# A change to a kernel

A Trainium2 kernel in raw Bass. Each change is traced through the code before it is run; then its result is given, and at the end why.

## The inputs

From the reference program:

~~~python
kernel_name = 'mk_seq_preln_d1_jaxref_r8_e69fda'
_drawn_inputs = setup_inputs
def setup_inputs(seed: int=0):
    np.random.seed(seed)
    _w = jnp.asarray
    def _L0_attn_setup():
        import jax, jax.numpy as jnp
        import numpy as np
        B, S, D_IN, D_OUT = (4, 256, 256, 256)
        key = jax.random.key(seed)
        k1, k2, k3, k4 = jax.random.split(key, 4)
        x = jax.random.normal(k1, (B, S, D_IN), dtype=jnp.float32)
        scale = 1.0 / np.sqrt(D_IN)
        Wq = jax.random.normal(k2, (D_IN, D_OUT), dtype=jnp.float32) * scale
        Wk = jax.random.normal(k3, (D_IN, D_OUT), dtype=jnp.float32) * scale
        Wv = jax.random.normal(k4, (D_IN, D_OUT), dtype=jnp.float32) * scale
        return {'x': x, 'Wq': Wq, 'Wk': Wk, 'Wv': Wv}
    _L0_attn_in = _L0_attn_setup()
    def _L0_ffn_setup():
        import jax, jax.numpy as jnp
        import numpy as np
        B, S, H = (4, 128, 256)
        E = 16
        K = 2
        I = 128
        N_SHARED = 2
        I_SHARED = I * N_SHARED
        RATIO = 0.1
        EPS = 1e-09
        def _swiglu(x, wg, wu, wd):
            return jax.nn.silu(x @ wg) * (x @ wu) @ wd
        key = jax.random.key(seed)
        ks = jax.random.split(key, 9)
        scale = 0.02
        x = jax.random.normal(ks[0], (B, S, H), dtype=jnp.float32)
        centroids = jax.random.normal(ks[1], (E, H), dtype=jnp.float32)
        gate_bias = jnp.zeros((E,), dtype=jnp.float32)
        wg_s = jax.random.normal(ks[2], (H, I_SHARED), dtype=jnp.float32) * scale
        wu_s = jax.random.normal(ks[3], (H, I_SHARED), dtype=jnp.float32) * scale
        wd_s = jax.random.normal(ks[4], (I_SHARED, H), dtype=jnp.float32) * scale
        wg = jax.random.normal(ks[5], (E, H, I), dtype=jnp.float32) * scale
        wu = jax.random.normal(ks[6], (E, H, I), dtype=jnp.float32) * scale
        wd = jax.random.normal(ks[7], (E, I, H), dtype=jnp.float32) * scale
        return {'x': x, 'centroids': centroids, 'gate_bias': gate_bias, 'wg_s': wg_s, 'wu_s': wu_s, 'wd_s': wd_s, 'wg': wg, 'wu': wu, 'wd': wd}
    _L0_ffn_in = _L0_ffn_setup()
    _d = {'L0_attn_x': _L0_attn_in['x'], 'L0_attn_Wq': _L0_attn_in['Wq'], 'L0_attn_Wk': _L0_attn_in['Wk'], 'L0_attn_Wv': _L0_attn_in['Wv'], 'L0_ffn_centroids': _L0_ffn_in['centroids'], 'L0_ffn_gate_bias': _L0_ffn_in['gate_bias'], 'L0_ffn_wg_s': _L0_ffn_in['wg_s'], 'L0_ffn_wu_s': _L0_ffn_in['wu_s'], 'L0_ffn_wd_s': _L0_ffn_in['wd_s'], 'L0_ffn_wg': _L0_ffn_in['wg'], 'L0_ffn_wu': _L0_ffn_in['wu'], 'L0_ffn_wd': _L0_ffn_in['wd']}
    _x0 = _d['L0_attn_x']
    _d['L0_attn_x'] = jax.random.normal(jax.random.fold_in(jax.random.key(seed), 1), (4, 512, 256), dtype=_x0.dtype)
    del _x0
    return _d
def setup_inputs(seed=0):
    import zlib
    import numpy as np
    out = dict(_drawn_inputs(seed))
    spreads = {'L0_ffn_gate_bias': (0.0, 0.8)}
    factors = {'L0_ffn_centroids': 8.0,
     'L0_ffn_wg_s': 8.0,
     'L0_ffn_wu_s': 8.0,
     'L0_ffn_wd_s': 8.0,
     'L0_ffn_wg': 6.837,
     'L0_ffn_wu': 6.769,
     'L0_ffn_wd': 6.769}
    for name, (base, spread) in spreads.items():
        noise = np.random.default_rng([zlib.crc32(name.encode()), seed]).standard_normal(out[name].shape)
        drawn = base * np.exp(spread * noise) if base else spread * noise
        out[name] = jnp.asarray(drawn.astype(out[name].dtype))
    for name, factor in factors.items():
        out[name] = (out[name] * factor).astype(out[name].dtype)
    return out
~~~

## The kernel

This version passes the check below. Parts that the changes do not touch are left out, as marked.

~~~python
from contextlib import ExitStack
import concourse.bass as bass
from concourse import mybir
P = 128
ALU = mybir.AluOpType
ACT = mybir.ActivationFunctionType
AX = mybir.AxisListType.X
F32 = mybir.dt.float32
F32R = mybir.dt.float32r
BF16 = mybir.dt.bfloat16
U32 = mybir.dt.uint32
I32 = mybir.dt.int32
# ... lines 13 to 15 left out
SHARED_RATIO = 0.1
MASKED = -1e30
RING = 8
ID_BITS = 4
IDS = 4
def block_causal_attention_and_moe(
    nc: bass.Bass, x, Wq, Wk, Wv, centroids, gate_bias, wg_s, wu_s, wd_s, wg, wu, wd, out
):
    B, S, D = x.shape
    E, _, I = wg.shape
    TILES = B * S // P
    BT = S // P
    KC = D // P
    HALVES = wg_s.shape[1] // I
    assert D == 256 and I == P and BT == 4 and E == 16 and HALVES == 2
    SCALE = float(D) ** -0.5
    EXPERT_TILES = 2 * TILES + E
    ROUTED = EXPERT_TILES - 1
    WORDS = EXPERT_TILES // IDS
    LIST_TILES = TILES + 1
    LIST_ROWS = LIST_TILES * P
    ROW = D + 2
    WE = KC * 2 * I + D
    CT = 2
# ... lines 40 to 45 stand in the diff
        def sb(name, shape, dt=F32):
            return ctx.enter_context(nc.sbuf_tensor(name, shape, dt))
        def sem(name):
            return ctx.enter_context(nc.semaphore(name))
# ... lines 50 to 54 left out
        w_hi = sb("w_hi", [P, E + HALVES, WE], F32R)
        w_lo = sb("w_lo", [P, E + HALVES, WE], F32R)
        w_raw = sb("w_raw", [P, 2, WE])
        ident = sb("ident", [P, P])
        ident_b = sb("ident_b", [P, P], BF16)
# ... lines 60 to 69 stand in the diff
        veps1 = sb("veps1", [P, TILES])
        rstd1 = sb("rstd1", [P, TILES])
        stats2 = sb("stats2", [P, BT, 6])
# ... lines 73 to 80 left out
        en = sb("en", [P, BT, E])
# ... lines 82 to 86 left out
        ones_e = sb("ones_e", [P, E])
# ... lines 88 to 109 left out
        slot_u = sb("slot_u", [P, 2, BT], U32)
# ... lines 111 to 134 stand in the diff
        ends = sb("ends", [P, E])
# ... lines 136 to 142 left out
        spread = sb("spread", [P, 2 * EXPERT_TILES + WORDS])
# ... lines 144 to 160 stand in the diff
        ld_w = [sem(f"ld_w{k}") for k in range(2)]
# ... lines 162 to 169 left out
        ln1_done = sem("ln1_done")
# ... lines 171 to 174 left out
        pe_xT = sem("pe_xT"); a_xT = sem("a_xT"); d_xT = sem("d_xT")
        pe_qT = sem("pe_qT"); a_qT = sem("a_qT"); d_qT = sem("d_qT")
        pe_v = sem("pe_v"); a_v = sem("a_v"); d_v = sem("d_v")
        pe_s = sem("pe_s"); d_max = sem("d_max"); d_nbias = sem("d_nbias"); a_exp = sem("a_exp")
        pe_pT = sem("pe_pT"); a_pT = sem("a_pT"); d_pT = sem("d_pT")
        pe_o = sem("pe_o"); d_rinv = sem("d_rinv"); d_o = sem("d_o")
        pe_x2T = sem("pe_x2T"); a_x2T = sem("a_x2T"); d_x2T = sem("d_x2T")
        pe_logit_T = sem("pe_logit_T"); a_logit_T = sem("a_logit_T"); pe_logit = sem("pe_logit"); d_logit = sem("d_logit"); a_en = sem("a_en")
# ... lines 183 to 186 left out
        hot_done = sem("hot_done"); ranks = sem("ranks"); ranks_read = sem("ranks_read")
        slots_done = sem("slots_done"); weights_done = sem("weights_done")
# ... lines 189 to 194 stand in the diff
        pe_t = sem("pe_t"); a_t = sem("a_t"); d_t = sem("d_t"); d_dest = sem("d_dest")
# ... lines 196 to 199 left out
        ld_both = [sem(f"ld_both{k}") for k in range(4)]
        f_part = sem("f_part"); f_done = sem("f_done")
        stored = sem("stored")
        x_v = x.rearrange("b (t p) d -> b p t d", p=P)
        both_v = expert_out.rearrange("(n t p c) d -> n p t c d", n=CHUNKS, p=P, c=2)
        out_chunks = out.rearrange("b (n t p) d -> (b n) p t d", t=CT, p=P)
        def need(eng, s, v):
            if v > 0:
                eng.wait_ge(s, v)
# ... lines 209 to 219 left out
        def split3(pe, acc, hi, lo, rhi, rlo, first, last):
# ... lines 221 to 226 stand in the diff
        def _(sp):
            sp.dma_start(res[:, 0:BT, :], x_v[0]).then_inc(ld_x[0], 16)
            for n, w in enumerate((Wq, Wk)):
                sp.dma_start(wqk_raw[:, n], w.rearrange("(c p) n -> p c n", p=P)).then_inc(ld_wqk, 16)
# ... lines 231 to 236 left out
            for k in range(HALVES):
                for half, w in enumerate((wg_s, wu_s)):
                    sp.dma_start(gate_up(k, half), w[:, k * I:(k + 1) * I].rearrange("(c p) i -> p c i", p=P)).then_inc(ld_w[k], 16)
                sp.dma_start(w_raw[:, k, KC * 2 * I:WE], wd_s[k * I:(k + 1) * I, :]).then_inc(ld_w[k], 16)
            sp.dma_start(bias_all[:], gate_bias.rearrange("(a e) -> a e", a=1).broadcast_to([P, E])).then_inc(ld_bias, 16)
# ... lines 242 to 253 stand in the diff
                sp.dma_start(ring[:, j % RING, :], expert_rows[bass.ds(row, P), :]).then_inc(ld_t[j % RING], 16)
# ... lines 255 to 260 stand in the diff
            for j in range(RING, ROUTED):
                row = first_row(j)
                sp.wait_ge(d_dest, 2 * (j - RING + 1))
                sp.wait_ge(pe_t, j - RING + 1)
                load_tile(j, row)
            for k in range(RING):
                sp.wait_ge(sc_y[k], 16 * len(range(k, ROUTED, RING)))
# ... lines 268 to 274 stand in the diff
            g = nc.gpsimd
# ... lines 276 to 315 left out
            def rsqrt(nth, tiles, mean_var, plus_eps, rs, mv_ready, added, ready):
                n = tiles.stop - tiles.start
                pool.wait_ge(mv_ready, nth + 1)
                g.tensor_scalar(plus_eps[:, tiles], mean_var[:, tiles, 1], LN_EPS, None, ALU.add).then_inc(added, 1)
                pool.wait_ge(added, nth + 1)
                g.tensor_tensor(rs[:, tiles], plus_eps[:, tiles], minus_half[:, 0:n], ALU.pow).then_inc(ready, 1)
            def weights_lo(s, e, k):
# ... lines 323 to 333 stand in the diff
                g.tensor_copy(rows[:, :, :, D].bitcast(U32), result_row[:]).then_inc(rows_named, 1)
# ... lines 335 to 345 stand in the diff
            def free_rows(b):
# ... lines 347 to 349 left out
            for nth, tiles in enumerate(STAT_TILES):
                rsqrt(nth, slice(tiles.start, tiles.stop), mv1, veps1, rstd1, ln1_mv, ln1_ve, ln1_rstd)
            for n in range(HALVES):
# ... lines 353 to 376 stand in the diff
                g.indirect_dma_start(expert_out, bass.IndirectOffsetOnAxis(dest[:, k:k + 1], 0),
                                     y_sb[:, k, :], None, bounds_check=RESULTS - 1, oob_is_err=False).then_inc(sc_y[k], 16)
        @block.scalar
        def _(act):
            a = nc.scalar
            def weights_hi(s, e, k, nth):
                act.wait_ge(ld_w[k], 48 * (nth + 1))
                a.activation(w_hi[:, e, :], w_raw[:, k, :], ACT.Copy).then_inc(w_hi_done, 1)
            def transposed(b, made, mine, hi, at, freed, freed_at, chunks=range(KC)):
                need(act, freed, freed_at)
                for c in chunks:
                    act.wait_ge(made, KC * b + c + 1)
                    a.activation(hi[:, c, :], bank[:, at + c, :], ACT.Copy).then_inc(mine, 1)
            def copy_logits(b, at=4):
                act.wait_ge(pe_logit_T, b + 1)
                a.activation(logit_T, bank[0:E, at, :], ACT.Copy).then_inc(a_logit_T, 1)
            def gates(b):
                act.wait_ge(d_logit, b + 1)
                a.activation(en[:], logit[:], ACT.Exp, scale=-1.0).then_inc(a_en, 1)
            def copy_rows(b):
                act.wait_ge(filled, 16)
                act.wait_ge(rows_free, b + 1)
# ... lines 399 to 412 stand in the diff
                    act.wait_ge(pe_v, 2 * b + n + 1)
                    a.activation(v_hi[:, 2 * n:2 * n + 2, :].rearrange("p t d -> p (t d)"), bank[:, n, :],
                                 ACT.Copy).then_inc(a_v, 1)
                for m in range(KC):
# ... lines 417 to 423 stand in the diff
                    need(act, pe_pT, BT * b + max(n - 1, 0))
                    a.activation(probs[:, n % 2, 0:cols], bank[:, 6 + n % 2, 0:cols], ACT.Exp, bias=nbias[:, i:i + 1],
                                 scale=SCALE, accum_out=rsum[:, i:i + 1]).then_inc(a_exp, 1)
                def probsT(n):
                    cols = (BT - n) * P
                    act.wait_ge(pe_pT, BT * b + n + 1)
                    need(act, pe_o, BT * b + max(n - 1, 0))
                    a.activation(pT_hi[:, n % 2, 0:cols], bank[:, n % 2, 0:cols], ACT.Copy).then_inc(a_pT, 1)
                exps(0)
# ... lines 433 to 455 stand in the diff
                    copy_rows(b - 1)
                weights_hi(HALVES + BT * b + 3, BT * b + 3, 1, 2 * b + 2)
            act.wait_ge(ld_wv, 16)
            a.activation(wv_hi[:], wv_raw, ACT.Copy).then_inc(wv_done, 1)
# ... lines 460 to 466 left out
            a.activation(cen_hi[:], bank[:, 3, 0:KC * E].rearrange("p (c e) -> p c e", c=KC),
                         ACT.Copy).then_inc(cen_hi_done, 1)
# ... lines 469 to 480 stand in the diff
            def silu(j):
                act.wait_ge(pe_gu, j + 1)
                a.activation(sg[:, j % 2, :], bank[:, 2 + j % 2, 0:I], ACT.Silu).then_inc(a_silu, 1)
# ... lines 484 to 496 left out
        def _(dve):
# ... lines 498 to 507 left out
            def normalized_input(b):
                dve.wait_ge(ln1_rstd, 1 if b == 0 else len(STAT_TILES))
                need(dve, pe_xT, KC * b)
                for t in range(BT):
                    at = BT * b + t
                    v.tensor_scalar(xn[:, t, :], res_tile(b, t), mv1[:, at:at + 1, 0], rstd1[:, at:at + 1],
                                    ALU.subtract, ALU.mult).then_inc(ln1_done, 1)
# ... lines 515 to 524 left out
            def sub(dst, src, hi):
                return v.tensor_tensor(dst, src, hi.bitcast(F32), ALU.subtract)
            def transposed(b, his, mine, lo, hi, at, freed, freed_at, chunks=range(KC)):
                need(dve, freed, freed_at)
                for c in chunks:
                    dve.wait_ge(his, KC * b + c + 1)
                    sub(lo[:, c, :], bank[:, at + c, :], hi[:, c, :]).then_inc(mine, 1)
# ... lines 532 to 556 left out
            def choose(b):
# ... lines 558 to 574 left out
            def take_ranks(b, at=5):
                dve.wait_ge(ranks, b + 1)
                v.tensor_tensor(pos[:], bank[:, at, 0:BT * E].rearrange("p (t e) -> p t e", t=BT),
                                list_at[:].unsqueeze(1).broadcast_to([P, BT, E]), ALU.add).then_inc(ranks_read, 1)
# ... lines 579 to 593 left out
            def count_in(b):
# ... lines 595 to 610 stand in the diff
                v.tensor_scalar(logit[:], bank[:, at, 0:BT * E].rearrange("p (t e) -> p t e", t=BT),
                                LEAST_LOGIT, None, ALU.max).then_inc(d_logit, 1)
            def batch(b, first, last):
# ... lines 614 to 620 left out
                for m in range(KC):
# ... lines 622 to 628 stand in the diff
                    v.reduce_max(smax[:, i:i + 1], bank[:, 6 + n % 2, 0:(i + 1) * P], AX).then_inc(d_max, 1)
                    dve.wait_ge(d_max, BT * b + n + 1)
                    v.tensor_scalar(nbias[:, i:i + 1], smax[:, i:i + 1], -SCALE, None, ALU.mult).then_inc(d_nbias, 1)
                def probsT(n):
                    cols = (BT - n) * P
                    dve.wait_ge(a_pT, BT * b + n + 1)
                    need(dve, pe_o, BT * b + max(n - 1, 0))
                    sub(pT_lo[:, n % 2, 0:cols], bank[:, n % 2, 0:cols], pT_hi[:, n % 2, 0:cols]).then_inc(d_pT, 1)
                def attended(n):
                    i = BT - 1 - n
                    dve.wait_ge(a_exp, BT * b + n + 1)
                    v.reciprocal(rinv[:, i:i + 1], rsum[:, i:i + 1]).then_inc(d_rinv, 1)
                    dve.wait_ge(d_rinv, BT * b + n + 1)
                    dve.wait_ge(pe_o, BT * b + n + 1)
                    r = res_tile(b, i)
                    v.scalar_tensor_tensor(out=r, in0=bank[:, 2 + n % 2, 0:D], scalar=rinv[:, i:i + 1], in1=r,
                                           op0=ALU.mult, op1=ALU.add).then_inc(d_o, 1)
                def attended_stats(n):
                    dve.wait_ge(d_o, BT * b + n + 1)
# ... lines 648 to 681 stand in the diff
                attended(3)
                attended_stats(3)
                batch_stats(b)
# ... lines 685 to 696 stand in the diff
            take_ranks(B - 1, 3)
            place(B - 1)
# ... lines 699 to 711 stand in the diff
            step(v.tensor_tensor_scan(ends[:], ones_e[:], tiles_f[:], 0.0, ALU.mult, ALU.add))
# ... lines 713 to 726 left out
            own_tile = ident[:, 0:EXPERT_TILES]
            v.tensor_scalar(spread[:, 0:EXPERT_TILES], own_tile, tile_end[:, 0:1], None, ALU.mult).then_inc(spread_done, 1)
# ... lines 729 to 741 stand in the diff
                dve.wait_ge(a_t, j + 1)
                sub(gT_lo[:, j % 4, :], bank[:, j % 2, 0:D], gT_hi[:, j % 4, :]).then_inc(d_t, 1)
# ... lines 744 to 749 left out
            def hidden_lo(j):
                dve.wait_ge(a_hT, j + 1)
                sub(hT_lo[:, j % 2, :], bank[:, 4 + j % 2, 0:P], hT_hi[:, j % 2, :]).then_inc(d_hT, 1)
            pipelined([(2, tile_lo_and_gate), (0, hidden), (-1, hidden_lo)])
# ... lines 754 to 762 stand in the diff
                for t in range(BT):
                    ins = pe.transpose(bank[:, to, t * P:(t + 1) * P], src[:, t, c * P:(c + 1) * P], ident[:])
                ins.then_inc(made, 1)
# ... lines 766 to 787 left out
            def logits_T(b, to=4):
                pe.wait_ge(d_x2T, KC * (b + 1))
                for c in range(KC):
                    ins = split3(pe, bank[0:E, to, :], cen_hi[:, c, :], cen_lo[:, c, :], x2T_hi[:, c, :], x2T_lo[:, c, :],
                                 c == 0, c == KC - 1)
                ins.then_inc(pe_logit_T, 1)
            def logits(b, to=5):
                pe.wait_ge(a_logit_T, b + 1)
# ... lines 796 to 824 stand in the diff
                    pe.matmul(ranked[:, (t + 1) * E:].rearrange("p (t e) -> p t e", e=E), ones_b[:],
                              hot_b[:, t:t + 1, :].broadcast_to([P, BT - t, E]), start=False, stop=False)
                pe.matmul(ranked.rearrange("p (t e) -> p t e", e=E), ones_b[:],
                          hot_sum[:].unsqueeze(1).broadcast_to([P, BT + 1, E]), start=False, stop=True).then_inc(ranks, 1)
            def batch(b, first, last):
                pe.wait_ge(d_xT, KC * (b + 1))
                need(pe, d_pT, BT * b)
                for n in range(2):
                    for t in (2 * n, 2 * n + 1):
                        for c in range(KC):
                            at = slice(t * P, (t + 1) * P)
# ... lines 836 to 842 left out
                for m in range(KC):
                    for c in range(KC):
                        at = slice(m * P, (m + 1) * P)
                        ins = split3(pe, bank[:, 2 + m, :], a_hi[:, c, at], a_lo[:, c, at], xT_hi[:, c, :], xT_lo[:, c, :],
                                     c == 0, c == KC - 1)
# ... lines 848 to 853 stand in the diff
                    i = BT - 1 - n
                    need(pe, a_exp, BT * b + max(n - 1, 0))
                    s = bank[:, 6 + n % 2, :]
                    cols = max((i + 1) * P, 2 * P)
                    at = slice(i * P, (i + 1) * P)
# ... lines 859 to 862 left out
                def probsT(n):
                    pe.wait_ge(a_exp, BT * b + n + 1)
                    if n > 1:
                        pe.wait_ge(d_pT, BT * b + n - 1)
                    for kb in range(BT - n):
                        at = slice(kb * P, (kb + 1) * P)
                        ins = pe.transpose(bank[:, n % 2, at], probs[:, n % 2, at], ident[:])
                    ins.then_inc(pe_pT, 1)
                def attend(n):
# ... lines 872 to 874 left out
                    for kb in range(BT - n):
                        at = slice(kb * P, (kb + 1) * P)
# ... lines 877 to 881 left out
                if not first:
                    logits_T(b - 1)
                scores(1)
# ... lines 885 to 947 stand in the diff
                pe.wait_ge(d_t, j + 1)
            def routed_gate_up(j):
                for c in range(KC):
                    at = slice(c * P, (c + 1) * P)
# ... lines 952 to 957 left out
            def await_hidden(j):
# ... lines 959 to 964 stand in the diff
                split3(pe, bank[:, 6 + j % 2, 0:D], hT_hi[:, j % 2, :], hT_lo[:, j % 2, :], rhi, rlo, True, True)\
                    .then_inc(pe_y, 1)
# ... lines 967 to 977 stand in the diff
# ... lines 978 to 997 left out
~~~

## The check

Each version is built for the chip and then run in the instruction-level simulator with its race detector on. The run must end, and the outputs must be finite and agree with the reference within bounds. A version can fail by a data race, a semaphore race, a deadlock, NaN or inf, wrong values, a read of memory that it has not written, or a refusal by the build. The simulator fills memory that was never written with NaN and refuses most reads of bytes that still belong to an earlier tile.

## Change 1, to the kernel above

~~~diff
--- before.py
+++ after.py
@@ -40,6 +40,7 @@
     CHUNKS = TILES // CT
     RESULTS = 2 * TILES * P
     expert_rows = nc.dram_tensor("expert_rows", (E * LIST_ROWS, ROW), F32, kind="Internal").ap()
+    x2T_kept = nc.dram_tensor("x2T_kept", (B - 1, P, 2 * KC * S), F32, kind="Internal").ap()
     expert_out = nc.dram_tensor("expert_out", (RESULTS, D), F32, kind="Internal").ap()
     ctx = ExitStack()
     with ctx:
@@ -60,10 +61,6 @@
         mask_b = sb("mask_b", [P, P], BF16)
         before_b = sb("before_b", [P, P], BF16)
         ones_b = sb("ones_b", [P, P], BF16)
-        a_hi = sb("a_hi", [P, KC, D], F32R)
-        a_lo = sb("a_lo", [P, KC, D], F32R)
-        wv_hi = sb("wv_hi", [P, KC, D], F32R)
-        wv_lo = sb("wv_lo", [P, KC, D], F32R)
         cen_hi = sb("cen_hi", [P, KC, E], F32R)
         cen_lo = sb("cen_lo", [P, KC, E], F32R)
         mv1 = sb("mv1", [P, TILES, 2])
@@ -111,24 +108,28 @@
         with ExitStack() as attention:
             def asb(name, shape, dt=F32):
                 return attention.enter_context(nc.sbuf_tensor(name, shape, dt))
+            a_hi = asb("a_hi", [P, KC, D], F32R)
+            a_lo = asb("a_lo", [P, KC, D], F32R)
+            wv_hi = asb("wv_hi", [P, KC, D], F32R)
+            wv_lo = asb("wv_lo", [P, KC, D], F32R)
             xn = asb("xn", [P, BT, D])
             x2 = asb("x2", [P, BT, D])
             probs = asb("probs", [P, 2, S])
             wqkT = x2[:].rearrange("p (w c) n -> p w c n", w=2)
-            xT_hi = asb("xT_hi", [P, KC, S], F32R)
-            xT_lo = asb("xT_lo", [P, KC, S], F32R)
-            qT_hi = asb("qT_hi", [P, KC, S], F32R)
-            qT_lo = asb("qT_lo", [P, KC, S], F32R)
-            v_hi = asb("v_hi", [P, BT, D], F32R)
-            v_lo = asb("v_lo", [P, BT, D], F32R)
-            pT_hi = asb("pT_hi", [P, 2, S], F32R)
-            pT_lo = asb("pT_lo", [P, 2, S], F32R)
-            x2T_hi, x2T_lo = pT_hi, pT_lo
+            qT = asb("qT", [P, 2, KC, S], F32R)
+            xT = asb("xT", [P, 2, KC, S], F32R)
+            v_both = asb("v_both", [P, 2, BT, D], F32R)
+            x2T = asb("x2T", [P, 2, KC, S], F32R)
+            pT = asb("pT", [P, 2, 2, S], F32R)
+            qT_hi, qT_lo = qT[:, 0], qT[:, 1]
+            xT_hi, xT_lo = xT[:, 0], xT[:, 1]
+            v_hi, v_lo = v_both[:, 0], v_both[:, 1]
+            x2T_hi, x2T_lo = x2T[:, 0], x2T[:, 1]
+            pT_hi, pT_lo = pT[:, 0], pT[:, 1]
             logit_T = xn[0:E, 0:2, :].rearrange("p t d -> p (t d)")
-            hs_hi = asb("hs_hi", [P, HALVES, S], F32R)
-            hs_lo = asb("hs_lo", [P, HALVES, S], F32R)
-            hs = asb("hs", [P, HALVES, S])
+            hs = probs
             wqk_raw = probs[:].rearrange("p w (c n) -> p w c n", c=KC)
+            back = [qT, xT, v_both[:].rearrange("p h t d -> p h (t d)").rearrange("p h (c s) -> p h c s", c=KC), x2T]
         cnt = sb("cnt", [P, E])
         cnt_i = sb("cnt_i", [P, E], I32)
         tiles_f = sb("tiles_f", [P, E])
@@ -144,17 +145,21 @@
         repeated = sb("repeated", [P, EXPERT_TILES], U32)
         tile_at = sb("tile_at", [1, EXPERT_TILES], U32)
         word = sb("word", [1, WORDS], U32)
+        sg = sb("sg", [P, 2, I])
+        h = sb("h", [P, 2, I])
+        hT_hi = sb("hT_hi", [P, 2, P], F32R)
+        hT_lo = sb("hT_lo", [P, 2, P], F32R)
+        hs_odd = sb("hs_odd", [P, 2, HALVES, S], F32R)
+        hs_parts = [(pT_hi, pT_lo), (hs_odd[:, 0], hs_odd[:, 1])]
+        both_a = sb("both_a", [P, 2, CT, 2, D])
         ring = sb("ring", [P, RING, ROW])
         dest = sb("dest", [P, RING], U32)
         gate = sb("gate", [P, RING])
         gT_hi = sb("gT_hi", [P, 4, D], F32R)
         gT_lo = sb("gT_lo", [P, 4, D], F32R)
-        sg = sb("sg", [P, 2, I])
-        h = sb("h", [P, 2, I])
-        hT_hi = sb("hT_hi", [P, 2, P], F32R)
-        hT_lo = sb("hT_lo", [P, 2, P], F32R)
         y_sb = sb("y_sb", [P, RING, D])
-        both = sb("both", [P, 4, CT, 2, D])
+        both_b = sb("both_b", [P, 2, CT, 2, D])
+        both = [both_a[:, 0], both_a[:, 1], both_b[:, 0], both_b[:, 1]]
         bank = ctx.enter_context(nc.psum_tensor("bank", [P, 8, 512], F32))
         ld_wqk = sem("ld_wqk"); ld_wv = sem("ld_wv"); ld_cen = sem("ld_cen"); ld_bias = sem("ld_bias")
         ld_x = [sem(f"ld_x{b}") for b in range(B)]
@@ -189,6 +194,7 @@
         spread_done = sem("spread_done"); table_sums = sem("table_sums")
         repeats_done = sem("repeats_done"); tiles_done = sem("tiles_done"); words_done = sem("words_done")
         sent = sem("sent")
+        kept = sem("kept"); x2T_back = [sem(f"x2T_back{b}") for b in range(B - 1)]
         pe_g = sem("pe_g"); pe_u = sem("pe_u"); a_gs = sem("a_gs"); d_hs = sem("d_hs")
         a_hs = sem("a_hs"); hs_split = sem("hs_split"); pe_down = sem("pe_down"); d_shared = sem("d_shared")
         ld_t = [sem(f"ld_t{k}") for k in range(RING)]
@@ -221,6 +227,7 @@
             pe.matmul(acc, lo, rhi, start=first, stop=False)
             pe.matmul(acc, hi, rlo, start=False, stop=False)
             return pe.matmul(acc, hi, rhi, start=False, stop=last)
+        DOWN = [6, 2, 6, 4]
         STAT_TILES = [range(0, BT), range(BT, TILES - BT), range(TILES - BT, TILES)]
         block = ctx.enter_context(nc.Block())
         @block.sync
@@ -242,12 +249,25 @@
             sp.wait_ge(consts, 1)
             sp.dma_start(expert_rows.rearrange("(e l p) r -> l p e r", e=E, p=P)[0],
                          padding.unsqueeze(1).broadcast_to([P, E, ROW])).then_inc(filled, 16)
+            def flat(four):
+                return four.rearrange("p h c s -> p (h c s)").bitcast(F32)
+            def keep_x2T(b):
+                sp.wait_ge(d_x2T, KC * (b + 1))
+                sp.dma_start(x2T_kept[b], flat(x2T[:])).then_inc(kept, 16)
             for e in range(E):
                 k = e % 2
+                if e > BT and e % BT == 2:
+                    keep_x2T(e // BT - 1)
                 sp.wait_ge(w_lo_done, e + HALVES - 1)
                 for half, w in enumerate((wg, wu)):
                     sp.dma_start(gate_up(k, half), w[e].rearrange("(c p) i -> p c i", p=P)).then_inc(ld_w[k], 16)
                 sp.dma_start(w_raw[:, k, KC * 2 * I:WE], wd[e]).then_inc(ld_w[k], 16)
+            sp.wait_ge(kept, 16 * (B - 1))
+            sp.wait_ge(pe_s, BT * B)
+            for b in range(B - 1):
+                if b == 2:
+                    sp.wait_ge(pe_o, BT * B)
+                sp.dma_start(flat(back[b][:]), x2T_kept[b]).then_inc(x2T_back[b], 16)
             def first_row(j):
                 return sp.value_load(tile_at[0:1, j:j + 1], min_val=0, max_val=E * LIST_ROWS - P)
             def load_tile(j, row):
@@ -255,6 +275,7 @@
             sp.wait_ge(tiles_done, 1)
             first_rows = [first_row(j) for j in range(RING)]
             sp.wait_ge(filled, 16)
+            sp.wait_ge(pe_u, HALVES * 2)
             sp.wait_ge(sent, 16 * 2 * TILES)
             for j in range(RING):
                 load_tile(j, first_rows[j])
@@ -268,7 +289,7 @@
             for n in range(CHUNKS):
                 if n >= 4:
                     sp.wait_ge(f_done, n - 3)
-                sp.dma_start(both[:, n % 4], both_v[n]).then_inc(ld_both[n % 4], 16)
+                sp.dma_start(both[n % 4], both_v[n]).then_inc(ld_both[n % 4], 16)
             sp.wait_ge(stored, 16 * CHUNKS)
         @block.gpsimd
         def _(pool):
@@ -323,11 +344,6 @@
                 pool.wait_ge(w_hi_done, s + 1)
                 g.tensor_tensor(w_lo[:, e, :], w_raw[:, k, :], w_hi[:, e, :].bitcast(F32),
                                 ALU.subtract).then_inc(w_lo_done, 1)
-            def shared_lo(b):
-                for half in range(HALVES):
-                    pool.wait_ge(a_hs, HALVES * b + half + 1)
-                    g.tensor_tensor(hs_lo[:, half, :], hs[:, half, :], hs_hi[:, half, :].bitcast(F32),
-                                    ALU.subtract).then_inc(hs_split, 1)
             def name_rows(b):
                 pool.wait_ge(filled, 16)
                 pool.wait_ge(weights_done, b + 1)
@@ -335,11 +351,11 @@
                 g.tensor_copy(rows[:, :, :, D + 1], weight[:]).then_inc(rows_named, 1)
                 pool.wait_ge(rows_named, 3 * b + 2)
                 g.tensor_scalar(result_row[:], result_row[:], float(2 * BT * P), None, ALU.add).then_inc(rows_named, 1)
-            def send_rows(b):
+            def send_rows(b, *choices):
                 pool.wait_ge(rows_named, 3 * b + 3)
                 pool.wait_ge(rows_copied, 2 * (b + 1))
                 pool.wait_ge(slots_done, b + 1)
-                for c in range(2):
+                for c in choices:
                     for t in range(BT):
                         g.indirect_dma_start(expert_rows, bass.IndirectOffsetOnAxis(slot_u[:, c, t:t + 1], 0),
                                              rows[:, c, t, :], None).then_inc(sent, 16)
@@ -353,24 +369,23 @@
                 weights_lo(n, E + n, n)
             table_consts()
             def batch(b, first, last):
-                weights_lo(HALVES + BT * b, BT * b, 0)
-                if not first:
-                    shared_lo(b - 1)
-                for n in range(1, BT - 1):
+                for n in range(BT - 1):
                     weights_lo(HALVES + BT * b + n, BT * b + n, n % 2)
                 if not first:
                     name_rows(b - 1)
+                if last:
+                    send_rows(b - 1, 0)
                 rsqrt(b, slice(0, BT), mv2, veps2, rstd2, ln2_mv, ln2_ve, ln2_rstd)
                 if last:
-                    send_rows(b - 1)
+                    send_rows(b - 1, 1)
                 weights_lo(HALVES + BT * b + BT - 1, BT * b + BT - 1, (BT - 1) % 2)
                 if not first and not last:
-                    send_rows(b - 1)
+                    send_rows(b - 1, 0, 1)
                 if not first:
                     free_rows(b - 1)
             over_batches(batch)
             name_rows(B - 1)
-            send_rows(B - 1)
+            send_rows(B - 1, 0, 1)
             for j in range(ROUTED):
                 k = j % RING
                 pool.wait_ge(a_y, j + 1)
@@ -399,14 +414,14 @@
                 act.wait_ge(ln2_done, BT * (b + 1))
                 for c in range(2):
                     a.activation(rows[:, c, :, 0:D], x2[:], ACT.Copy).then_inc(rows_copied, 1)
-            def shared_silu(b):
-                for half in range(HALVES):
-                    act.wait_ge(pe_g, HALVES * b + half + 1)
-                    a.activation(hs[:, half, :], bank[:, half, :], ACT.Silu).then_inc(a_gs, 1)
-            def shared_hi(b):
-                for half in range(HALVES):
-                    act.wait_ge(d_hs, HALVES * b + half + 1)
-                    a.activation(hs_hi[:, half, :], hs[:, half, :], ACT.Copy).then_inc(a_hs, 1)
+            def shared_silu(b, half):
+                act.wait_ge(pe_g, HALVES * b + half + 1)
+                need(act, hs_split, HALVES * (b - 1) + half + 1)
+                a.activation(hs[:, half, :], bank[:, half, :], ACT.Silu).then_inc(a_gs, 1)
+            def shared_hi(b, half):
+                act.wait_ge(d_hs, HALVES * b + half + 1)
+                need(act, pe_down, 2 * (b - 1))
+                a.activation(hs_parts[b % 2][0][:, half, :], hs[:, half, :], ACT.Copy).then_inc(a_hs, 1)
             def batch(b, first, last):
                 need(act, pe_o, BT * b)
                 for n in range(2):
@@ -417,7 +432,8 @@
                     act.wait_ge(pe_qT, KC * b + m + 1)
                     a.activation(qT_hi[:, m, :], bank[:, 2 + m, :], ACT.Copy).then_inc(a_qT, 1)
                 if not first:
-                    transposed(b - 1, pe_x2T, a_x2T, x2T_hi, 4, pe_o, BT * b)
+                    need(act, kept, 16 * (b - 1))
+                    transposed(b - 1, pe_x2T, a_x2T, x2T_hi, 4, pe_logit_T, b - 1)
                 def exps(n):
                     i, cols = BT - 1 - n, (BT - n) * P
                     act.wait_ge(d_nbias, BT * b + n + 1)
@@ -433,23 +449,19 @@
                 if not first:
                     copy_logits(b - 1)
                 exps(1)
+                probsT(0)
                 if not first:
                     gates(b - 1)
+                exps(2)
+                probsT(1)
                 weights_hi(HALVES + BT * b, BT * b, 0, 2 * b + 1)
-                if not first:
-                    shared_silu(b - 1)
-                probsT(0)
-                exps(2)
+                exps(3)
+                probsT(2)
                 weights_hi(HALVES + BT * b + 1, BT * b + 1, 1, 2 * b + 1)
-                if not first:
-                    shared_hi(b - 1)
-                probsT(1)
-                exps(3)
-                weights_hi(HALVES + BT * b + 2, BT * b + 2, 0, 2 * b + 2)
-                probsT(2)
                 if not last:
                     transposed(b + 1, pe_xT, a_xT, xT_hi, 6, pe_s, BT * (b + 1), [0])
                 probsT(3)
+                weights_hi(HALVES + BT * b + 2, BT * b + 2, 0, 2 * b + 2)
                 if not last:
                     transposed(b + 1, pe_xT, a_xT, xT_hi, 6, pe_s, BT * (b + 1), [1])
                 if not first:
@@ -469,12 +481,25 @@
             for n in range(HALVES):
                 weights_hi(n, E + n, n, 0)
             over_batches(batch)
-            transposed(B - 1, pe_x2T, a_x2T, x2T_hi, 6, pe_o, BT * B)
-            copy_logits(B - 1, 2)
-            gates(B - 1)
-            shared_silu(B - 1)
-            copy_rows(B - 1)
-            shared_hi(B - 1)
+            last = B - 1
+            shared_silu(0, 0)
+            shared_silu(0, 1)
+            act.wait_ge(kept, 16 * last)
+            transposed(last, pe_x2T, a_x2T, x2T_hi, 6, pe_logit_T, last)
+            a.activation(en[:, 0, 0:1], ident[:, 0:1], ACT.Exp)
+            shared_hi(0, 0)
+            copy_logits(last, 2)
+            shared_hi(0, 1)
+            gates(last)
+            copy_rows(last)
+            for half in range(HALVES):
+                shared_silu(1, half)
+            for b in range(1, B):
+                for half in range(HALVES):
+                    shared_hi(b, half)
+                if b < last:
+                    for half in range(HALVES):
+                        shared_silu(b + 1, half)
             def tile_hi(j):
                 act.wait_ge(pe_t, j + 1)
                 a.activation(gT_hi[:, j % 4, :], bank[:, j % 2, 0:D], ACT.Copy).then_inc(a_t, 1)
@@ -595,16 +620,19 @@
                 v.tensor_reduce(in_batch[:], hot_b[:, 0:BT].rearrange("p t e -> p e t"), AX, ALU.add).then_inc(sum_step, 1)
                 dve.wait_ge(sum_step, b + 1)
                 v.tensor_tensor(hot_sum[:], hot_sum[:], in_batch[:], ALU.add).then_inc(sum_done, 1)
-            def shared_hidden(b, *halves):
-                for half in halves:
-                    dve.wait_ge(a_gs, HALVES * b + half + 1)
-                    dve.wait_ge(pe_u, HALVES * b + half + 1)
-                    v.tensor_tensor(hs[:, half, :], hs[:, half, :], bank[:, 4 + half, :], ALU.mult).then_inc(d_hs, 1)
+            def shared_hidden(b, half):
+                dve.wait_ge(a_gs, HALVES * b + half + 1)
+                dve.wait_ge(pe_u, HALVES * b + half + 1)
+                v.tensor_tensor(hs[:, half, :], hs[:, half, :], bank[:, 4 + half, :], ALU.mult).then_inc(d_hs, 1)
+            def shared_lo(b, half):
+                dve.wait_ge(a_hs, HALVES * b + half + 1)
+                hi, lo = hs_parts[b % 2]
+                sub(lo[:, half, :], hs[:, half, :], hi[:, half, :]).then_inc(hs_split, 1)
             def add_shared(b):
                 for n in range(2):
                     dve.wait_ge(pe_down, 2 * b + n + 1)
                     r = res[:, BT * b + 2 * n:BT * b + 2 * n + 2, :].rearrange("p t d -> p (t d)")
-                    v.scalar_tensor_tensor(out=r, in0=bank[:, 4 + n, :], scalar=SHARED_RATIO, in1=r,
+                    v.scalar_tensor_tensor(out=r, in0=bank[:, DOWN[b] + n, :], scalar=SHARED_RATIO, in1=r,
                                            op0=ALU.mult, op1=ALU.add).then_inc(d_shared, 1)
             def clamped(b, at=5):
                 dve.wait_ge(pe_logit, b + 1)
@@ -622,7 +650,7 @@
                     dve.wait_ge(a_qT, KC * b + m + 1)
                     sub(qT_lo[:, m, :], bank[:, 2 + m, :], qT_hi[:, m, :]).then_inc(d_qT, 1)
                 if not first:
-                    transposed(b - 1, a_x2T, d_x2T, x2T_lo, x2T_hi, 4, pe_o, BT * b)
+                    transposed(b - 1, a_x2T, d_x2T, x2T_lo, x2T_hi, 4, None, 0)
                 def row_max(n):
                     i = BT - 1 - n
                     dve.wait_ge(pe_s, BT * b + n + 1)
@@ -648,34 +676,31 @@
                     v.bn_stats(stats2[:, BT - 1 - n, :], res_tile(b, BT - 1 - n)).then_inc(ln2_stats, 1)
                 row_max(0)
                 row_max(1)
+                if not last:
+                    normalized_input(b + 1)
                 if not first:
                     clamped(b - 1)
-                    if not last:
-                        normalized_input(b + 1)
-                    choose(b - 1)
-                    shared_hidden(b - 1, *range(HALVES))
                 probsT(0)
                 row_max(2)
-                if first:
-                    normalized_input(b + 1)
-                else:
+                if not first:
+                    choose(b - 1)
+                probsT(1)
+                attended(0)
+                row_max(3)
+                if not first:
                     weigh(b - 1)
-                attended(0)
-                probsT(1)
-                row_max(3)
+                    take_ranks(b - 1)
+                probsT(2)
                 attended_stats(0)
-                if not first:
-                    take_ranks(b - 1)
                 attended(1)
-                probsT(2)
-                attended_stats(1)
                 if not last:
                     transposed(b + 1, a_xT, d_xT, xT_lo, xT_hi, 6, pe_s, BT * (b + 1), [0])
                 else:
                     place(b - 1)
                     count_in(b - 1)
+                probsT(3)
+                attended_stats(1)
                 attended(2)
-                probsT(3)
                 if not last:
                     transposed(b + 1, a_xT, d_xT, xT_lo, xT_hi, 6, pe_s, BT * (b + 1), [1])
                 attended_stats(2)
@@ -685,12 +710,14 @@
                 if not first and not last:
                     place(b - 1)
                     count_in(b - 1)
-                    add_shared(b - 1)
             over_batches(batch)
             dve.wait_ge(rows_copied, 2 * (B - 1))
             normalized(B - 1)
-            transposed(B - 1, a_x2T, d_x2T, x2T_lo, x2T_hi, 6, pe_o, BT * B)
-            add_shared(B - 2)
+            shared_hidden(0, 0)
+            transposed(B - 1, a_x2T, d_x2T, x2T_lo, x2T_hi, 6, None, 0)
+            shared_hidden(0, 1)
+            shared_lo(0, 0)
+            shared_lo(0, 1)
             clamped(B - 1, 3)
             choose(B - 1)
             weigh(B - 1)
@@ -699,13 +726,10 @@
             count = bank[:, 3, BT * E:(BT + 1) * E]
             v.tensor_tensor(list_end[:], count, list_at[:], ALU.add).then_inc(ranks_read, 1)
             v.tensor_scalar(cnt[:], count, float(P - 1), None, ALU.add).then_inc(ranks_read, 1)
-            shared_hidden(B - 1, *range(HALVES))
-            for half in range(HALVES):
-                dve.wait_ge(a_hs, HALVES * (B - 1) + half + 1)
-                sub(hs_lo[:, half, :], hs[:, half, :], hs_hi[:, half, :]).then_inc(hs_split, 1)
+            shared_hidden(1, 0)
+            shared_hidden(1, 1)
             step_base[0], n_step[0] = ROUTE_STEPS * B, 0
             dve.wait_ge(ranks_read, B + 2)
-            dve.wait_ge(hs_split, HALVES * B)
             step(v.tensor_copy(cnt_i[:], cnt[:]))
             step(v.tensor_scalar(cnt_i[:], cnt_i[:], P.bit_length() - 1, None, ALU.arith_shift_right))
             step(v.tensor_copy(tiles_f[:], cnt_i[:]))
@@ -729,13 +753,25 @@
             step(v.tensor_tensor(tile_f[:], tile_f[:], tile_end[:], ALU.subtract))
             v.tensor_scalar(spread[:, EXPERT_TILES:2 * EXPERT_TILES], own_tile, tile_f[:, 0:1], None,
                             ALU.mult).then_inc(spread_done, 1)
+            for half in range(HALVES):
+                shared_lo(1, half)
+            add_shared(0)
+            for half in range(HALVES):
+                shared_hidden(2, half)
             dve.wait_ge(table_sums, 1)
-            sums = bank[:, 2, 0:2 * EXPERT_TILES + WORDS]
+            sums = bank[:, 6, 0:2 * EXPERT_TILES + WORDS]
             v.tensor_copy(tile_at[:], sums[0:1, 0:EXPERT_TILES]).then_inc(tiles_done, 1)
             v.tensor_scalar(repeated[:], sums[:, EXPERT_TILES:2 * EXPERT_TILES], lane[:, 0:1], float(RESULTS),
                             ALU.is_gt, ALU.mult).then_inc(repeats_done, 1)
             v.tensor_copy(word[:], sums[0:1, 2 * EXPERT_TILES:]).then_inc(words_done, 1)
-            add_shared(B - 1)
+            for half in range(HALVES):
+                shared_lo(2, half)
+            add_shared(1)
+            for half in range(HALVES):
+                shared_hidden(3, half)
+                shared_lo(3, half)
+            add_shared(2)
+            add_shared(3)
             dve.wait_ge(repeats_done, 1)
             def tile_lo_and_gate(j):
                 k = j % RING
@@ -754,9 +790,9 @@
             for n in range(CHUNKS):
                 r = res[:, n * CT:(n + 1) * CT, :]
                 dve.wait_ge(ld_both[n % 4], 16 * (n // 4 + 1))
-                v.tensor_tensor(r, r, both[:, n % 4, :, 0, :], ALU.add).then_inc(f_part, 1)
+                v.tensor_tensor(r, r, both[n % 4][:, :, 0, :], ALU.add).then_inc(f_part, 1)
                 dve.wait_ge(f_part, n + 1)
-                v.tensor_tensor(r, r, both[:, n % 4, :, 1, :], ALU.add).then_inc(f_done, 1)
+                v.tensor_tensor(r, r, both[n % 4][:, :, 1, :], ALU.add).then_inc(f_done, 1)
         @block.tensor
         def _(pe):
             def transpose_rows(src, c, to, made):
@@ -796,29 +832,34 @@
                 for t in range(BT):
                     ins = pe.transpose(bank[:, to, t * E:(t + 1) * E], logit_T[:, t * P:(t + 1) * P], ident[0:E, 0:E])
                 ins.then_inc(pe_logit, 1)
-            def shared_in(b, part, to, made, halves=range(HALVES), chunks=range(KC)):
-                for half in halves:
-                    for c in chunks:
-                        at = slice((2 * c + part) * I, (2 * c + part + 1) * I)
-                        ins = split3(pe, bank[:, to + half, :], w_hi[:, E + half, at], w_lo[:, E + half, at],
-                                     x2T_hi[:, c, :], x2T_lo[:, c, :], c == 0, c == KC - 1)
-                    if chunks[-1] == KC - 1:
-                        ins.then_inc(made, 1)
-            def shared_down(b, tiles=range(BT)):
+            def gate(b, half):
+                if b < B - 1:
+                    pe.wait_ge(x2T_back[b], 16)
+                need(pe, a_gs, HALVES * (b - 1) + half + 1)
+                shared_in(b, half, 0, half).then_inc(pe_g, 1)
+            def up(b, half):
+                need(pe, d_hs, HALVES * (b - 1) + half + 1)
+                shared_in(b, half, 1, 4 + half).then_inc(pe_u, 1)
+            def shared_in(b, half, part, to):
+                for c in range(KC):
+                    at = slice((2 * c + part) * I, (2 * c + part + 1) * I)
+                    ins = split3(pe, bank[:, to, :], w_hi[:, E + half, at], w_lo[:, E + half, at],
+                                 back[b][:, 0, c, :], back[b][:, 1, c, :], c == 0, c == KC - 1)
+                return ins
+            def shared_down(b):
                 pe.wait_ge(hs_split, HALVES * (b + 1))
+                hi, lo = hs_parts[b % 2]
                 at = slice(KC * 2 * I, WE)
-                for t in tiles:
-                    if t == 2:
-                        pe.wait_ge(ranks_read, b + 1)
+                for t in range(BT):
                     for half in range(HALVES):
                         own = slice(t * P, (t + 1) * P)
-                        ins = split3(pe, bank[:, 4 + t // 2, t % 2 * D:(t % 2 + 1) * D], hs_hi[:, half, own], hs_lo[:, half, own],
-                                     w_hi[:, E + half, at], w_lo[:, E + half, at], half == 0, half == HALVES - 1)
+                        ins = split3(pe, bank[:, DOWN[b] + t // 2, t % 2 * D:(t % 2 + 1) * D], hi[:, half, own],
+                                     lo[:, half, own], w_hi[:, E + half, at], w_lo[:, E + half, at],
+                                     half == 0, half == HALVES - 1)
                     if t % 2 == 1:
                         ins.then_inc(pe_down, 1)
-            def rank(b, ranked, of_bank):
+            def rank(b, ranked):
                 pe.wait_ge(hot_done, b + 1)
-                pe.wait_ge(*of_bank)
                 ranked = ranked[:, 0:(BT + 1) * E]
                 pe.matmul(ranked, before_b[:], hot_b[:].rearrange("p t e -> p (t e)"), start=True, stop=False)
                 for t in range(BT):
@@ -848,6 +889,7 @@
                     ins.then_inc(pe_qT, 1)
                 if not first:
                     pe.wait_ge(ln2_done, BT * b)
+                    need(pe, ranks_read, b - 1)
                     for c in range(KC):
                         transpose_rows(x2, c, 4 + c, pe_x2T)
                 def scores(n):
@@ -885,63 +927,72 @@
                 if not first:
                     logits(b - 1)
                 pe.wait_ge(d_v, 2 * (b + 1))
-                if not first:
-                    shared_in(b - 1, 0, 0, pe_g)
-                    pe.wait_ge(d_logit, b)
-                    shared_in(b - 1, 1, 4, pe_u)
-                    pe.wait_ge(a_gs, HALVES * b)
                 probsT(0)
                 scores(2)
+                probsT(1)
                 attend(0)
-                probsT(1)
                 scores(3)
                 if not first:
-                    rank(b - 1, bank[:, 5], (d_hs, HALVES * b))
+                    rank(b - 1, bank[:, 5])
+                probsT(2)
                 attend(1)
-                probsT(2)
                 if not last:
                     pe.wait_ge(ln1_done, BT * (b + 2))
                     transpose_rows(xn, 0, 6, pe_xT)
+                probsT(3)
                 attend(2)
-                probsT(3)
                 if not last:
                     transpose_rows(xn, 1, 7, pe_xT)
                 attend(3)
-                if not first and not last:
-                    shared_down(b - 1)
             over_batches(batch)
-            shared_down(B - 2, [0, 1, 2])
+            last = B - 1
+            gate(0, 0)
+            gate(0, 1)
+            pe.wait_ge(ranks_read, last)
+            up(0, 0)
             pe.wait_ge(ln2_done, BT * B)
             for c in range(KC):
                 transpose_rows(x2, c, 6 + c, pe_x2T)
-            shared_down(B - 2, [3])
+            up(0, 1)
             pe.wait_ge(d_o, BT * B)
-            logits_T(B - 1, 2)
-            pe.wait_ge(d_pT, BT * B)
-            shared_in(B - 1, 0, 0, pe_g, [0], [0])
-            logits(B - 1, 3)
-            shared_in(B - 1, 0, 0, pe_g, [0], [1])
-            shared_in(B - 1, 0, 0, pe_g, [1])
-            pe.wait_ge(d_shared, 2 * (B - 1))
-            shared_in(B - 1, 1, 4, pe_u, [0])
-            rank(B - 1, bank[:, 3], (d_logit, B))
-            shared_in(B - 1, 1, 4, pe_u, [1])
-            shared_down(B - 1, [0, 1])
+            logits_T(last, 2)
+            gate(1, 0)
+            logits(last, 3)
+            up(1, 0)
+            gate(1, 1)
+            up(1, 1)
+            rank(last, bank[:, 3])
+            shared_down(0)
+            for half in range(HALVES):
+                gate(2, half)
+                up(2, half)
+            pe.wait_ge(ranks_read, B + 2)
+            shared_down(1)
             pe.wait_ge(table_consts_done, 1)
             pe.wait_ge(spread_done, 3)
-            pe.matmul(bank[:, 2, 0:2 * EXPERT_TILES + WORDS], ones_e[:, 0:1].broadcast_to([P, P]), spread[:], start=True, stop=True).then_inc(table_sums, 1)
-            shared_down(B - 1, [2, 3])
+            pe.wait_ge(d_shared, 2)
+            pe.matmul(bank[:, 6, 0:2 * EXPERT_TILES + WORDS], ones_e[:, 0:1].broadcast_to([P, P]), spread[:],
+                      start=True, stop=True).then_inc(table_sums, 1)
+            for half in range(HALVES):
+                gate(3, half)
+                up(3, half)
+            words, experts = {}, {}
+            def take_word(n):
+                words[n] = pe.value_load(word[0:1, n:n + 1])
+            def take_expert(j):
+                experts[j] = pe.snap((words[j // IDS] >> (ID_BITS * (j % IDS))) & (E - 1), min_val=0, max_val=E - 1)
+            pe.wait_ge(words_done, 1)
+            for n in range(WORDS):
+                take_word(n)
+            take_expert(0)
+            shared_down(2)
+            shared_down(3)
             def transpose_tile(j):
                 k = j % RING
                 pe.wait_ge(ld_t[k], 16 * (j // RING + 1))
                 for c in range(KC):
                     ins = pe.transpose(bank[:, j % 2, c * P:(c + 1) * P], ring[:, k, c * P:(c + 1) * P], ident[:])
                 ins.then_inc(pe_t, 1)
-            words, experts = {}, {}
-            def take_word(n):
-                words[n] = pe.value_load(word[0:1, n:n + 1])
-            def take_expert(j):
-                experts[j] = pe.snap((words[j // IDS] >> (ID_BITS * (j % IDS))) & (E - 1), min_val=0, max_val=E - 1)
             def weights_of(j, at):
                 return w_hi[:, bass.ds(experts[j], 1), at], w_lo[:, bass.ds(experts[j], 1), at]
             def await_tile(j):
@@ -959,6 +1010,8 @@
                 pe.wait_ge(d_hT, j + 1)
             def hidden_T(j):
                 pe.wait_ge(d_h, j + 1)
+                if j < 2:
+                    pe.wait_ge(d_shared, 7 + j)
                 pe.transpose(bank[:, 4 + j % 2, 0:P], h[:, j % 2, :], ident[:]).then_inc(pe_hT, 1)
             def routed_down(j):
                 rhi, rlo = weights_of(j, slice(KC * 2 * I, WE))
@@ -967,11 +1020,7 @@
                 del experts[j]
             pe.wait_ge(w_lo_done, E + HALVES)
             pe.wait_ge(a_gs, HALVES * B)
-            pe.wait_ge(d_shared, 2 * B)
-            pe.wait_ge(words_done, 1)
-            for n in range(WORDS):
-                take_word(n)
-            take_expert(0)
+            pe.wait_ge(d_shared, 6)
             pipelined([(0, await_tile), (2, transpose_tile), (0, routed_gate_up), (-2, await_hidden), (-1, hidden_T),
                        (-2, routed_down)])
 _INS = ['L0_attn_x', 'L0_attn_Wq', 'L0_attn_Wk', 'L0_attn_Wv', 'L0_ffn_centroids', 'L0_ffn_gate_bias', 'L0_ffn_wg_s',
~~~

### Trace

1. The diff, in order.
   - New DRAM tensor `x2T_kept`.
   - `a_hi`/`a_lo`/`wv_hi`/`wv_lo` move into the attention scope. qT, xT, v, x2T and pT become paired buffers, and x2T no longer shares pT. `hs` becomes `probs`; `back` lists reload targets.
   - After the scope: `sg`, `h`, `hT_*` move, and `hs_odd`, `both_a`, `both_b` are new.
   - New semaphores `kept`, `x2T_back[b]`, and a table `DOWN`.
   - SP: `keep_x2T`, the reloads, a `pe_u` wait, `both[n % 4]`.
   - Pool: `shared_lo` leaves; `send_rows` takes choices.
   - ACT: per-half silu and hi, reordered batch, new tail.
   - DVE: per-half hidden and lo, `normalized_input` placed earlier, reordered batch, new tail.
   - PE: `gate`/`up`/`shared_down` move to the tail, `rank` loses a wait, batch order changes, the table matmul goes to bank 6, and `d_shared` waits change.

2. Space. Attention scope after, per partition: four 2048 B weights = 8192; `xn`, `x2`, `probs` = 12288; qT, xT, v_both, x2T, pT = 5 × 8192 = 40960. Total 61440 B. Before, the same data took 8192 outside plus 12288 + 32768 + 12288 inside = 65536 B. This shrinks by 4096 B. The named part after the scope (from `sg` on) is 4096 + 8192 + 8192 + 8256 + 64 + 8192 + 8192 + 8192 = 53376 B plus the tables, some of whose lines are left out. No excess is visible.

3. Does the save of x2T deadlock? `if e > BT and e % BT == 2` gives e = 6, 10, 14, hence `keep_x2T(0)`, `(1)`, `(2)`. `keep_x2T(0)` waits for d_x2T ≥ 2, which DVE makes early in batch 1; expert 6 is needed by ACT only after `probsT(3)` of batch 1. In batch 2 ACT needs kept ≥ 16, from e = 6. In batch 3 it needs 32, from e = 10, reached once w_lo_done ≥ 10 (expert 7, batch 1). At the tail 48 comes from e = 14, reached once w_lo_done ≥ 14 (expert 11, batch 2). No cycle.

4. Can the shared count `kept` be met by mixed DMAs? ACT writes x2T(1) only after kept ≥ 16, and `keep_x2T(1)` waits for d_x2T ≥ 4, which follows that write. So only one save is in flight at a time. The DMA page of the Trainium skill warns against two transfers in flight on one semaphore; that does not arise here.

5. Is x2T overwritten while read? ACT waits for `pe_logit_T, b - 1`, the last reader `logits_T(b-2)`, and for the save. DVE passes `None, 0`; `need` skips it at v = 0, and its `a_x2T` wait carries the ACT order. Closed.

6. Reload targets. qT and xT are overwritten after pe_s ≥ 16. The last qT and xT readers are those scores, and the projections reading xT precede them on PE, whose matmuls complete in program order. v_both (b = 2) waits for pe_o ≥ 16. `gate` waits for `x2T_back[b]`, one semaphore per load.

7. Bank 5 in a batch. PE writes x2T into banks 4 and 5 after `ranks_read, b - 1`, so `take_ranks(b-2)` is finished. `rank` now waits only for hot_done, which comes from DVE after `clamped`; the body of `choose` is left out.

8. DVE batch, new position of `normalized_input`. The printed order is now
   `row_max(0)`, `row_max(1)`, `if not last: normalized_input(b + 1)`, and then `if not first: clamped(b - 1)`.
   Before, for b = 1 and 2, `clamped(b - 1)` came first. `clamped` begins with `dve.wait_ge(pe_logit, b + 1)`, so with argument b − 1 it waits for pe_logit ≥ b, the end of the PE `logits` transposes. Which buffer did that wait protect?

9. The buffer is `xn`. An unchanged line says `logit_T = xn[0:E, 0:2, :].rearrange("p t d -> p (t d)")`: partitions 0–15, first two row tiles of xn. ACT writes it in `copy_logits`, after pe_logit_T, with no other wait. PE reads it in `logits`, after a_logit_T. DVE writes `xn[:, t, :]` for t = 0..3 in `normalized_input`, covering those bytes at t = 0 and 1.

10. Batch b = 1 by hand, `normalized_input(2)`. Its waits are ln1_rstd ≥ 3 (`len(STAT_TILES)`) and pe_xT ≥ KC·2 = 4. pe_xT 4 came from the batch 0 transposes of xn for batch 1. `row_max(1)` before it waits for pe_s ≥ 6.
   - PE order: `scores(0)`, `logits_T(0)`, `scores(1)`, `logits(0)`. pe_s = 6 proves that `logits_T(0)` ended, but says nothing of `logits(0)`, which follows `scores(1)` and waits for a_logit_T ≥ 1.
   - ACT order: `exps(0)`, `copy_logits(0)`, `exps(1)`. pe_s = 6 proves nothing about `copy_logits(0)`, because `scores(1)` needs only a_exp ≥ 4, the end of batch 0.

11. Does any other wait order the pair? `row_max(1)` adds d_max ≥ 6, DVE's own. Both attention waits in `normalized_input` are satisfied early. In the other direction, `copy_logits(0)` waits only for pe_logit_T ≥ 1 and never for ln1_done. Thus the ACT write of `logit_T` and the DVE write of xn tiles 0 and 1 have no order, and neither do the PE read in `logits(0)` and the DVE write. The architecture page of the Trainium skill says the engines are independent and synchronize only through semaphores, so queue placement gives nothing.

12. Batch 2 repeats this with `normalized_input(3)` against `copy_logits(1)` and `logits(1)`. Batch 0 has no logits; batch 3 has no next input. If ACT lands last, partitions 0–15 of the next batch's xn hold logits, and `transpose_rows(xn, 0, 6, pe_xT)` feeds them to attention; if DVE lands first or midway, routing may read normalized input.

13. The remaining tail, briefly. `hs = probs` is first written after pe_g ≥ 1, behind the probs readers on PE. The `pT` parts are reused for even b with pe_down ≥ 2(b−1). The table matmul waits for `d_shared, 2`, so add_shared(0) has finished with bank 6. The `hs_odd` write waits for d_hs ≥ 3, behind the final logits clamp on DVE. No earlier failure is seen.

14. Weighing: the build and slots look sound, and no wait cycle appears. The missing order on `xn`/`logit_T` exists in batches 1 and 2 on every schedule, because it is the absence of any semaphore path. The race detector should report it before wrong values could be compared. The forecast is a data race between DVE's `normalized_input(2)` and the ACT/PE use of `logit_T`.

Verdict before the run: it fails with a data race (chance of passing: 4 in 100).

### Result

The version failed with a data race.

~~~text
RaceCondition: Single-core race (core 0)
WRITE(xn) without proper synchronization with prior op READ(xn) which is PE instruction #199, but this WRITE is only synchronized with PE instructions through #198.
Prior Instruction I-3466 :  PE Matmult wait:S[a_logit_T]>=1 out=[dt.float32@bank_set+2560:[[4096, 128], [1, 16]]] in=[dt.float32@ident_set:[[128, 16], [1, 16]], dt.float32@xn_set:[[1024, 16], [1, 128]]] start_tensor_calc=True stop_tensor_calc=True is_transpose=True tile_size=(32, 128) tile_position=(0, 0) 
Current Instruction I-2258 : DVE TensorScalarPtr wait:S[pe_xT]>=4 out=[dt.float32@xn_set:[[1024, 128], [1, 256]]] in=[dt.float32@res_set+2048:[[4096, 128], [1, 256]], dt.float32@mv1_set+16:[[32, 128], [2, 1]], dt.float32@rstd1_set+8:[[16, 128], [1, 1]]] op0=AluOpType.subtract reverse0=False op1=AluOpType.mult reverse1=False apply_transpose=False is_tensor_scalar_addr=False is_scalar_tensor_tensor=False is_tensor_tensor_scan=False negate_second_output=False  update:S[ln1_done]++1
~~~

## Trying a fix

Steps 8 to 11 found this fault: the message's WRITE is `normalized_input(2)`, waiting for `pe_xT` 4; its READ(xn), PE instruction #199, is a `logits(0)` transpose after `a_logit_T` 1. The write needs the `pe_logit` wait in `clamped` first, in batches 1 and 2.

~~~diff
--- before.py
+++ after.py
@@ -677,8 +677,8 @@
                 row_max(0)
                 row_max(1)
+                if not first:
+                    clamped(b - 1)
                 if not last:
                     normalized_input(b + 1)
-                if not first:
-                    clamped(b - 1)
                 probsT(0)
                 row_max(2)
~~~

`clamped(b - 1)` waits for the end of `logits(b - 1)`, which itself waits for the ACT copy, so both uses of `logit_T` precede the new `xn`. No wait cycle appears: PE reaches `logits` without that batch's `normalized_input`, and needs `ln1_done` only later. Space is unchanged. The remaining risk is a hidden fault in the long tail or in the memory that the tables now share with the attention buffers; its printed waits trace clean. Chance of passing: 83 in 100.

The patched version passed the check.

The pass confirms that with `clamped(b - 1)` first, the detector finds no unordered access to `xn`, and no second fault shows; the patched version was not run on a chip. The patch cures the fault: DVE now waits for `pe_logit` before it overwrites `logit_T`. In batches 1 and 2 it gives up starting `normalized_input` before the logits are done. A buffer of its own for `logit_T`, outside `xn`, was another place to mend.

## Why change 1 failed

The deciding rule is in the Trainium skill's architecture page: engines run independently and only semaphores order them. Before the change, the wait for `pe_logit` inside `clamped` stood ahead of the `normalized_input` call and protected the bytes under `logit_T`. A chip could therefore be harmed, with logits in `xn` or normalized input in the routing.

The trace in hindsight. Steps 8 to 11 decided it. The ACT pair of step 11 was not named in the message but follows from the same missing wait. Step 7 leaned on the left-out body of `choose`. The pass of the patched version settles, for the simulator only, the doubts on the saves, reloads and bank reuse in steps 3 to 7 and 13. Step 12's corruption of values was not observed, since the run stopped at the race. Step 12 is wrong where it lets routing read normalized input if DVE lands first: ACT then overwrites those bytes and `logits` waits for `a_logit_T`, so only `xn` is harmed; routing reads normalized input only where a DVE write lands after the ACT copy and before the PE read of those bytes.

To carry over. When a call is moved ahead of another on the same engine, list the waits inside the call it passes and check every alias of the buffers it reads or writes, since a wait meant for a PSUM read may also be what protects an SBUF alias.
